# A change to a kernel

A Trainium2 kernel in raw Bass. Each change is traced through the code before it is run; then its result is given, and at the end why.

## The inputs

From the reference program:

~~~python
kernel_name = 'mk_decoder_postln_d2_seqx_r4_91c077'
~~~

The reference program's inputs, by name, type and shape:

~~~text
x: float32 [8, 256, 512]
ctx_2048: float32 [8, 256, 512]
mask_BxSxS2_ff0: float32 [8, 256, 256]
L0_attn_Wq: float32 [512, 2048]
L0_attn_Wk: float32 [512, 1024]
L0_attn_Wv: float32 [512, 1024]
L0_attn_Wg: float32 [512, 8]
L0_attn_Wc: float32 [2048, 512]
L0_attn_bc: float32 [512]
L0_ffn_w_router: float32 [512, 128]
L0_ffn_w_gate: float32 [512, 2048]
L0_ffn_w_up: float32 [512, 2048]
L0_ffn_w_down: float32 [256, 512]
L0_ffn_amplitudes: float32 [128, 8, 2]
L0_ffn_expert_scale: float32 [128]
L0_ffn_shared_w_gate: float32 [512, 512]
L0_ffn_shared_w_up: float32 [512, 512]
L0_ffn_shared_w_down: float32 [512, 512]
L1_attn_Wq: float32 [512, 512]
L1_attn_Wk: float32 [128, 512]
L1_attn_Wv: float32 [128, 512]
L1_attn_memory: float32 [128, 128]
L1_attn_memory_norm: float32 [128, 1]
L1_attn_memory_weight: float32 [1]
L1_xattn_wq: float32 [512, 512]
L1_xattn_bq: float32 [512]
L1_xattn_wk: float32 [512, 512]
L1_xattn_bk: float32 [512]
L1_xattn_wv: float32 [512, 512]
L1_xattn_bv: float32 [512]
L1_xattn_wo: float32 [512, 512]
L1_xattn_bo: float32 [512]
L1_ffn_router_w: float32 [8, 512]
L1_ffn_down_w: float32 [8, 16, 512]
L1_ffn_up_w: float32 [8, 512, 16]
~~~

## The kernel

This version passes the check below. Parts that the changes do not touch are left out, as marked.

~~~python
from contextlib import ExitStack
import numpy as np
import concourse.bass as bass
from concourse import mybir
F32 = mybir.dt.float32
F32R = mybir.dt.float32r
BF16 = mybir.dt.bfloat16
I32 = mybir.dt.int32
ALU = mybir.AluOpType
ACTF = mybir.ActivationFunctionType
AX = mybir.AxisListType
NT = 16
NP = 4
KC = 4
MAGIC = 12582912.0
NEG = -1.0e30
class Queue:
    def __init__(self, sem):
        self.sem, self.n, self.ops, self.seen, self.last = sem, 0, [], {}, None
    def wait(self, *tokens):
        for t in tokens:
            if t is None:
                continue
            sem, value = t
            if self.seen.get(sem.name, 0) < value:
                self.seen[sem.name] = value
                self.ops.append(["wait", (sem, value), {}, None])
    def put(self, name, *a, **k):
        self.ops.append([name, a, k, None])
        self.last = self.ops[-1]
    def mark(self):
        if self.last is None:
            return None
        if self.last[3] is None:
            self.n += 1
            self.last[3] = (self.sem, 1, self.n)
        return (self.sem, self.last[3][2])
    def step(self):
        t = self.mark()
        self.wait(t)
        return t
# ... lines 42 to 52 left out
    def take(self, n=1):
        starts = [b for b in range(0, 8, n) if not any(self.busy[b:b + n])]
        b = min(starts, key=lambda s: (n == 1 and not self.busy[s ^ 1], max(self.age[s:s + n])))
        for i in range(b, b + n):
            self.busy[i] = True
            self.pe.wait(*self.free[i])
        return b
    def give(self, b, n, *tokens):
        self.clock += 1
        for i in range(b, b + n):
            self.busy[i], self.free[i], self.age[i] = False, tokens, self.clock
def decoder(nc, d, out):
    ctx = ExitStack()
    with ctx:
        sems = [0]
        def sem(name):
            return ctx.enter_context(nc.semaphore(name))
        PE, ACT, DVE, POOL, SP = (Queue(sem(n)) for n in ("s_pe", "s_act", "s_dve", "s_pool", "s_sp"))
        QS = (PE, ACT, DVE, POOL)
        PS = ctx.enter_context(nc.psum_tensor("PS", [128, 8, 512], F32))
        banks = Banks(PE)
        def load(dst, src, after=()):
            SP.wait(*after)
            sems[0] += 1
            s = sem(f"s_d{sems[0]}")
            SP.put("dma", dst, src)
            SP.last[3] = (s, 16, 16)
            return (s, 16)
# ... lines 81 to 87 left out
        xN = tensor(ctx, "xN", [128, NT, 512])
# ... lines 89 to 91 left out
        idF = tensor(ctx, "idF", [128, 128])
# ... lines 93 to 95 left out
        st = tensor(ctx, "st", [128, 4, 6])
# ... lines 97 to 101 left out
        tx = [None] * NT
# ... lines 103 to 112 left out
        t_const = POOL.mark()
        def split(dh, dl, src, *after, lo=None):
            ACT.wait(*after)
            ACT.put("activation", dh, src, ACTF.Copy)
            th = ACT.mark()
            q = lo or DVE
            q.wait(th, *after)
            q.put("tensor_tensor", dl, src, dh.bitcast(F32), ALU.subtract)
            return th, q.mark()
        def mm3(o, s, m, first, last, pick_s, pick_m):
            sh, sl = s
            mh, ml = m
            for i, (a, b) in enumerate(((sh, mh), (sh, ml), (sl, mh))):
                PE.put("matmul", o, pick_s(a), pick_m(b), start=first and i == 0, stop=last and i == 2)
        def norm_parts(tiles):
            n = len(tiles)
            def stats():
                for i, t in enumerate(tiles):
                    DVE.wait(tx[t])
                    DVE.put("bn_stats", st[:, i, :], xN[:, t, :])
                DVE.step()
                for i, t in enumerate(tiles):
                    DVE.put("bn_aggr", mv[:, i, :], st[:, i, :])
                DVE.step()
                DVE.put("tensor_scalar", nv[:, 0:n], mv[:, 0:n, 1], 1e-5, None, ALU.add)
                DVE.step()
            def seed():
                DVE.put("tensor_scalar", ny[:, 0:n].bitcast(I32), nv[:, 0:n].bitcast(I32), -0.5, float(0x5f3759df),
                        ALU.mult, ALU.add)
                DVE.step()
                newton(2)
            def newton(times):
                for _ in range(times):
# ... lines 146 to 150 left out
                    DVE.put("scalar_tensor_tensor", out=ny[:, 0:n], in0=nb[:, 0:n], scalar=1.5, in1=ny[:, 0:n],
                            op0=ALU.add, op1=ALU.mult)
                    DVE.step()
            def apply(q):
                q.wait(DVE.mark())
                for i, t in enumerate(tiles):
                    q.put("tensor_scalar", xN[:, t, :], xN[:, t, :], mv[:, i, 0:1], ny[:, i:i + 1],
                          ALU.subtract, ALU.mult)
                    tx[t] = q.mark()
                return tx[t]
# ... lines 161 to 185 left out
        def add_to_x(t, src, *after):
            DVE.wait(tx[t], *after)
            DVE.put("tensor_tensor", xN[:, t, :], src, xN[:, t, :], ALU.add)
            tx[t] = DVE.mark()
            return tx[t]
        def turn(tiles, kc):
            b = banks.take()
            PE.wait(t_const)
            for i, t in enumerate(tiles):
                PE.wait(tx[t])
                PE.put("transpose", PS[:, b, i * 128:(i + 1) * 128], xN[:, t, kc * 128:(kc + 1) * 128], idF[:, :])
            return b, PE.mark()
        def turn_split(p, tX, XH, XL):
            toks = []
            for kc in range(KC):
                b, t = turn(range(4 * p, 4 * p + 4), kc)
                c = slice(512 * p, 512 * p + 512)
                th, tl = split(XH[:, kc, c], XL[:, kc, c], PS[:, b, :], t)
                banks.give(b, 1, tl)
                toks += [th, tl]
            tX[p] = toks
        def drive(J, prep, s1, rows, st, pv, pv_at, fins, pv_lag=2, lead=15):
            acts = {}
            def at(slot, order, f, *a):
                acts.setdefault(slot, []).append((order, len(acts), f, a))
            for j in range(J):
                base = 8 * j
                for i, f in enumerate(prep(j)):
                    at(base - lead + i, 6 + i, f)
                for u, o in enumerate((0, 0, 1, 2, 2, 3, 4, 4)):
                    at(base - 8 + o, 0 if u in (0, 2, 3, 5, 6) else 2, s1, j, u)
                at(base - 3, 4, rows, j)
                for u in range(8):
                    at(base + u, 1, st, j, u)
                for g, u in enumerate(pv_at):
# ... lines 221 to 227 left out
        def sends(key, pairs, *after):
# ... lines 229 to 232 left out
            for dst, src in pairs:
                SP.put("dma", dst, src)
# ... lines 235 to 237 left out
        def add_pool(t, cols, src, *after):
            POOL.wait(tx[t], *after)
            POOL.put("tensor_tensor", xN[:, t, cols], src, xN[:, t, cols], ALU.add)
            tx[t] = POOL.mark()
            return tx[t]
        def turn_batch(j, XH, XL, done, *after):
            s = {}
            def high():
                b = s["b"] = banks.take(2)
                PE.wait(t_const, tx[2 * j], tx[2 * j + 1])
                for k in range(4):
                    for i in (0, 1):
                        PE.put("transpose", PS[:, b + k // 2, 256 * (k % 2) + 128 * i:256 * (k % 2) + 128 * i + 128],
                               xN[:, 2 * j + i, k * 128:k * 128 + 128], idF[:, :])
                s["v"] = PS[:, b:b + 2, :].rearrange("p k (a n) -> p (k a) n", a=2)
                ACT.wait(PE.mark(), *after)
                ACT.put("activation", XH[:, :, :], s["v"], ACTF.Copy)
                s["t"] = ACT.mark()
            def low():
                DVE.wait(s["t"], *after)
                DVE.put("tensor_tensor", XL[:, :, :], s["v"], XH[:, :, :].bitcast(F32), ALU.subtract)
# ... lines 259 to 262 left out
        def stack_q(key, z, QH, QL, *after):
            return sends(key, [(z[32 * r:32 * r + 32, :, :].rearrange("r (m i) t -> r i m t", i=4)[:, i, :, :].bitcast(F32),
                                s[32 * i:32 * i + 32, :, :].bitcast(F32))
                               for r, s in enumerate((QH, QH, QL)) for i in range(4)], *after)
        def maxima(key, M, mh, ml, z, t, *after):
            b = banks.take()
            PE.wait(t, t_const)
            for q in (0, 1):
                PE.put("transpose", PS[0:16, b, 128 * q:128 * q + 128], M[:, q, :], idF[:, :])
# ... lines 272 to 281 left out
            row_room.append(r)
            t1 = sends((key, "w"), [(r[i], s[:, :].bitcast(F32)) for i, s in enumerate((mh, ml))], th, tl)
# ... lines 284 to 289 left out
        def quotient32(nT, dT, rc, oN, *after):
            b1 = banks.take()
            b = banks.take(2)
            PE.wait(*after)
            for q in (0, 1):
                PE.put("transpose", PS[:, b1, 128 * q:128 * q + 128], dT[:, 128 * q:128 * q + 128], idF[:, :])
            for q in (0, 1):
                for g in range(4):
                    PE.put("transpose", PS[:, b + q, 128 * g:128 * g + 128], nT[:, g, 128 * q:128 * q + 128], idF[:, :])
            tp = PE.mark()
            DVE.wait(tp, *after)
            DVE.put("reciprocal", rc[:, :, :, 0].rearrange("p q (g i) -> p q i g", g=4),
                    PS[:, b1, 0:256].rearrange("p (q i r) -> p q i r", q=2, i=4)[:, :, :, 0:4])
            t = DVE.step()
            banks.give(b1, 1, t)
# ... lines 305 to 309 left out
        with ExitStack() as ph:
            W = lambda name, shape, dt=F32: tensor(ph, name, shape, dt)
            XH, XL = W("aXH", [128, KC, 2048], F32R), W("aXL", [128, KC, 2048], F32R)
            gQK, gV, gC = W("gQK", [128, KC, 384]), W("gV", [128, KC, 256]), W("gC", [128, 2, 512])
            QKH, QKL = W("QKH", [128, KC, 384], F32R), W("QKL", [128, KC, 384], F32R)
            VH, VL = W("VH", [128, KC, 256], F32R), W("VL", [128, KC, 256], F32R)
            CH, CL = W("CH", [128, 2, 512], F32R), W("CL", [128, 2, 512], F32R)
            V = W("V", [128, NT, 2, 130])
            qk = W("qk", [128, 3, 512])
# ... lines 319 to 321 left out
            aT = W("aT", [128, 2, 2, 384])
            yN = W("yN", [128, 2, 2, 2, 128])
            yH, yL = W("yH", [128, 2, 512], F32R), W("yL", [128, 2, 512], F32R)
            lg, lz, l1 = W("lg", [128, NT * 8]), W("lz", [128, NT * 8]), W("l1", [128, NT * 8])
            wg, wgH, wgL = W("wg", [128, KC, 8]), W("wgH", [128, KC, 8], F32R), W("wgL", [128, KC, 8], F32R)
            MSK, UT, DM = W("MSK", [128, 128]), W("UT", [128, 256]), W("DM", [128, 2, 128])
            bc = W("bc", [128, 512])
            nr, nr2 = W("nr", [128, 2, 2, 1]), W("nr2", [128, 2, 2, 1])
            xst = [V[:, 0:8, :, :].rearrange("p a b c -> p (a b c)")[:, 0:2048].rearrange("p (k n) -> p k n", k=4),
# ... lines 331 to 345 stand in the diff
            POOL.step()
            POOL.put("affine_select", out=MSK[:, :], in_=MSK[:, :], compare_op=ALU.is_gt, fill=0.0, base=0,
                     pattern=[[-1, 128]], channel_multiplier=1)
            POOL.put("affine_select", out=UT[:, 0:128], in_=UT[:, 0:128], compare_op=ALU.is_ge, fill=0.0, base=0,
                     pattern=[[1, 128]], channel_multiplier=-1)
# ... lines 351 to 364 stand in the diff
            t = DVE.step()
            banks.give(b, 1, t)
            ACT.wait(t)
            ACT.put("activation", l1[:, :], lz[:, :], ACTF.Abs)
            ACT.step()
# ... lines 370 to 376 left out
            DVE.wait(*tX[2], *tX[3])
            DVE.put("memset", V[:, :, :, 128:129], 1.0)
            t_ones = DVE.mark()
            t_w = {"qk": None, "v": None, "c": None}
            def weights_qk(t, *after):
                ACT.wait(*after)
                POOL.wait(*after)
                t_w["qk"] = split(QKH[:, :, :], QKL[:, :, :], gQK[:, :, :], t, lo=POOL)
            def weights_v(t, *after):
                ACT.wait(*after)
                POOL.wait(*after)
                t_w["v"] = split(VH[:, :, :], VL[:, :, :], gV[:, :, :], t, lo=POOL)
            def weights_c(t, *after):
# ... lines 390 to 404 stand in the diff
            tq, tE, ta, ty, tyT = {}, {}, {}, {}, {}
            SC = 128.0 ** -0.5
            def stage_a(n):
                g, p = steps[n]
                c = slice(512 * p, 512 * p + 512)
                toks, tA = [], []
                for j in (0, 1):
# ... lines 412 to 416 left out
                    tA.append(POOL.mark())
                for m in range(3):
                    b = banks.take()
                    PE.wait(*t_w["qk"], *tX[p])
                    for kc in range(KC):
                        mm3(PS[:, b, :], (QKH, QKL), (XH, XL), kc == 0, kc == KC - 1,
# ... lines 423 to 426 left out
                    if q is ACT:
                        q.put("activation", qk[:, m, :], PS[:, b, :], ACTF.Copy)
                    else:
                        q.put("tensor_copy", qk[:, m, :], PS[:, b, :])
                    toks.append(q.mark())
# ... lines 432 to 435 left out
                for j in (0, 1):
# ... lines 437 to 452 left out
                    texp.append(t)
                for j in (0, 1):
# ... lines 455 to 457 left out
                    tE[n].append(POOL.mark())
            def stage_b(n):
                ta[n] = []
                for j in (0, 1):
                    b = banks.take(2)
                    PE.wait(*tq[n])
                    for h in (0, 1):
                        q0 = 256 * j
                        PE.put("matmul", PS[:, b + h, 0:256], qk[:, 2, q0:q0 + 128], qk[:, h, q0:q0 + 256],
                               start=True, stop=True)
                        PE.put("matmul", PS[:, b + h, 256:384], qk[:, 2, q0 + 128:q0 + 256], qk[:, h, q0 + 128:q0 + 256],
# ... lines 469 to 476 left out
                    DVE.put("tensor_tensor", aT[:, j, :, :], sq[:, :, :],
# ... lines 478 to 481 left out
                    ta[n].append(t)
            def stage_v(g, *after):
                for t in range(NT):
                    b = banks.take()
                    PE.wait(*t_w["v"], *tX[t // 4])
                    for kc in range(KC):
                        mm3(PS[:, b, 0:256], (XH, XL), (VH, VL), kc == 0, kc == KC - 1,
# ... lines 489 to 499 left out
            def stage_c(n):
                g, p = steps[n]
                ty[n] = []
                for j in (0, 1):
# ... lines 504 to 507 left out
                    for h in (0, 1):
                        PE.put("matmul", PS[:, b, 130 * h:130 * h + 129], aT[:, j, h, 0:128], v0, start=True, stop=True,
                               skip_group_check=True)
                    for h in (0, 1):
                        PE.put("matmul", PS[:, b + 1, 130 * h:130 * h + 129], aT[:, j, h, 128:256], v0,
                               start=True, stop=False, skip_group_check=True)
                        PE.put("matmul", PS[:, b + 1, 130 * h:130 * h + 129], aT[:, j, h, 256:384], v1,
# ... lines 515 to 519 left out
                    DVE.put("tensor_scalar", nr[:, :, :, :], y[:, :, :, 128:129], 1e-6, None, ALU.add)
# ... lines 521 to 527 left out
                    ty[n].append(t)
            def stage_d(n):
                tyT[n] = []
                for h in (0, 1):
                    b = banks.take()
                    for i in range(4):
                        j, tt = i // 2, i % 2
                        PE.wait(ty[n][j])
                        PE.put("transpose", PS[:, b, 128 * i:128 * i + 128], yN[:, j, tt, h, :], idF[:, :])
# ... lines 537 to 540 left out
                    th, tl = split(yH[:, h, :], yL[:, h, :], PS[:, b, :], t)
                    banks.give(b, 1, tl)
                    tyT[n] += [th, tl]
            def stage_e(n):
                g, p = steps[n]
                for i in range(4):
                    b = banks.take()
                    PE.wait(*tyT[n], *t_w["c"])
                    for h in (0, 1):
                        mm3(PS[:, b, :], (yH, yL), (CH, CL), h == 0, h == 1,
# ... lines 551 to 556 left out
            N = len(steps)
            for n in range(N + 2):
                if n < N:
                    g, p = steps[n]
                    stage_a(n)
# ... lines 562 to 567 stand in the diff
                    if p2 == NP - 1 and g2 + 1 < 8:
                        t = load(gC[:, :, :], d["Wc"][g2 + 1], after=t_w["c"])
                        weights_c(t, S["Er"])
                if 1 <= n <= N:
                    stage_c(n - 1)
                if n < N:
                    if p == 0 and g % 2 == 0:
                        stage_v(g, *S["C"])
                        if g + 2 < 8:
                            tv = PE.mark()
                            t = load(gV[:, :, :], d["Wv"][g // 2 + 1], after=t_w["v"])
# ... lines 579 to 583 left out
        with ExitStack() as ph:
# ... lines 585 to 587 left out
            ks = [W(f"cks{i}", [98, 16, 256], F32R) for i in range(3)]
# ... lines 589 to 605 left out
            POOL.put("memset", NGf[:, :], 0.0)
            POOL.step()
            POOL.put("affine_select", out=NGf[:, :], in_=NGf[:, :], compare_op=ALU.is_ge, fill=NEG, base=0,
                     pattern=[[0, 2], [1, 128]], channel_multiplier=-1)
# ... lines 610 to 618 stand in the diff
            def prep(j):
                z = j % 3
                def loads():
                    T["V", j] = sends(("cV", z), [(V[z][:, :, :], d["c"][:, 2 * j:2 * j + 2, :])], T.get(("pv", j - 3)))
                    for c in (0, 1):
                        T["kr", c] = sends(("ckr", c), [(kr[c][32 * r:32 * r + 32, :, :],
                                                        d["cS"][:, 8 * c:8 * c + 8, 256 * j:256 * j + 256])
                                                       for r in range(3)], *tkr[c])
                def stack(*toks):
                    T["q", j] = stack_q(("cq", z), qs[z], QH, QL, *toks, T.get(("st", j - 3)))
                def turned(i):
# ... lines 630 to 635 stand in the diff
                    ACT.put("activation", ks[z][0:96, h, :], kr[c][:, :, :], ACTF.Copy)
                    th = ACT.mark()
                    POOL.wait(th, T["kr", c], POOL.mark())
                    POOL.put("tensor_tensor", ks[z][32:64, h, :], kr[c][32:64, :, :], ks[z][32:64, h, :].bitcast(F32),
                             ALU.subtract)
# ... lines 641 to 647 stand in the diff
                PE.wait(T["q", j], *T["k", j, u // 4], t_ng)
                for a in (0, 1):
                    h = 2 * u + a
                    for q in (0, 1):
                        PE.put("matmul", PS[:, b + a, 256 * q:256 * q + 256], qs[z][0:96, h, 128 * q:128 * q + 128],
                               ks[z][0:96, h, :], start=True, stop=True, skip_group_check=True)
# ... lines 654 to 658 left out
                T["s", j] = DVE.mark()
                banks.give(b, 2, T["s", j])
            def rows(j):
                T["m", j], T["r", j] = maxima(("cr", 0), M[j % 2], mh, ml, qs[j % 3], T["s", j], T.get(("r", j - 1)),
                                              T.get(("st", j - 3)))
# ... lines 664 to 670 stand in the diff
                           start=True, stop=True, skip_group_check=True)
                    PE.put("matmul", PS[:, b + a, 256:512], ks[z][0:98, h, 0:128], qs[z][0:98, h, :],
                           start=False, stop=True, skip_group_check=True)
                    PE.put("matmul", PS[:, b + a, 128:384], idB[:, :], NGT[:, :],
                           start=False, stop=True, skip_group_check=True)
                t = PE.mark()
                T["st", j] = t
# ... lines 678 to 712 left out
        with ExitStack() as ph:
            W = lambda name, shape, dt=F32: tensor(ph, name, shape, dt)
            XH, XL = W("bXH", [128, KC, 2048], F32R), W("bXL", [128, KC, 2048], F32R)
# ... lines 716 to 718 left out
            mixed = W("mixed", [128, NT, 256])
            s1 = [W(f"s1{i}", [128, 512]) for i in range(2)]
            s2 = [W(f"s2{i}", [128, 512]) for i in range(2)]
            cf = W("cf", [128, NT, 8])
# ... lines 723 to 726 left out
            tX = [None] * NP
            ta_ = load(am[:, :, :], d["amp"])
            te_ = load(es[:, :], d["es"].rearrange("(n a) -> n a", a=1))
            tr_ = load(sg[1][:, :, 0:128], d["wr"])
            t0_ = load(sg[0][:, :, :], d["gu"][0])
# ... lines 732 to 734 left out
            DVE.put("tensor_reduce", am2[:, :], am[:, :, :], AX.X, ALU.add)
            DVE.step()
            DVE.put("tensor_reduce", ms[:, :], am2[:, :], AX.X, ALU.add)
            DVE.step()
            DVE.put("tensor_scalar", ms[:, :], ms[:, :], 1e-8, None, ALU.add)
# ... lines 740 to 751 left out
            tr = split(rH[:, :, :], rL[:, :, :], sg[1][:, :, 0:128], tr_)
            tcT, tlT = None, None
            tgate = {}
            def route(p):
                nonlocal tlT
                b = banks.take()
                PE.wait(*tr, *tX[p])
                for kc in range(KC):
                    mm3(PS[:, b, :], (rH, rL), (XH, XL), kc == 0, kc == KC - 1,
# ... lines 761 to 766 left out
            def choose(p, t):
# ... lines 768 to 770 left out
                for i in range(4):
                    PE.put("transpose", PS[:, b, 128 * i:128 * i + 128], lT[:, i, :], idF[:, :])
# ... lines 773 to 786 left out
                DVE.put("tensor_reduce", rs[:, :, 0], w[:, :, :], AX.X, ALU.add)
# ... lines 788 to 795 left out
                DVE.put("tensor_reduce", rz[:, :, 0], v8[:, :, 0:4], AX.X, ALU.add)
                DVE.step()
                DVE.put("memset", v8[:, :, 4:8], -1.0)
                DVE.put("tensor_scalar", rz[:, :, :], rz[:, :, :], 1e-8, None, ALU.add)
# ... lines 800 to 807 left out
            def coefficients(p):
# ... lines 809 to 813 left out
                for i in range(4):
                    PE.put("transpose", PS[:, b, 128 * i:128 * i + 128], w[:, i, :], idF[:, :])
# ... lines 816 to 835 left out
            ts1, ts2, tmx = [None, None], [None, None], [None] * NT
            def fetch(k):
                name, i = names[k]
                src = d[name] if i is None else d[name][i]
                tl_[k] = load(sg[k % 2][:, :, :], src, after=tw[k - 2] if k >= 2 else tr)
            def split_w(k):
                ACT.wait(tdone[k - 2] if k >= 2 else t_router if k else None)
                POOL.wait(tdone[k - 2] if k >= 2 else t_router if k else None)
                tw[k] = split(WH[k % 2][:, :, :], WL[k % 2][:, :, :], sg[k % 2][:, :, :], tl_[k], lo=POOL)
            n = 0
            def tile(k, t):
                nonlocal n
                b = banks.take()
                PE.wait(*tw[k], *tX[t // 4])
                for kc in range(KC):
                    mm3(PS[:, b, :], (XH, XL), (WH[k % 2], WL[k % 2]), kc == 0, kc == KC - 1,
# ... lines 852 to 949 left out
            def turned(t):
                z = t % 2
                b = banks.take(2)
                PE.wait(hs[t], tmx[t])
                for c in range(2):
                    PE.put("transpose", PS[:, b, 128 * c:128 * c + 128], mixed[:, t, 128 * c:128 * c + 128], idF[:, :])
                for c in range(4):
                    PE.put("transpose", PS[:, b + 1, 128 * c:128 * c + 128], s2[z][:, 128 * c:128 * c + 128], idF[:, :])
                tm = PE.mark()
                ts2[z] = tm
                ACT.wait(tT)
                DVE.wait(tT)
                toks = [*split(tH[:, 0:2, :], tL[:, 0:2, :], PS[:, b, 0:256].rearrange("p (a c) -> p a c", a=2), tm)]
                toks += split(tH[:, 2:6, :], tL[:, 2:6, :], PS[:, b + 1, :].rearrange("p (a c) -> p a c", a=4), tm)
                banks.give(b, 2, *toks)
                return toks
# ... lines 966 to 973 left out
        with ExitStack() as ph:
# ... lines 975 to 978 left out
            XH = [W(f"aXH{i}", [128, KC, 256], F32R) for i in range(2)]
            XL = [W(f"aXL{i}", [128, KC, 256], F32R) for i in range(2)]
# ... lines 981 to 985 left out
            ks = [W(f"aks{i}", [98, 8, 256], F32R) for i in range(2)]
# ... lines 987 to 1001 left out
            t_on = {}
# ... lines 1003 to 1026 left out
            def prep(j):
                bt, mp, z, y = j // 2, j % 2, j % 3, (j // 2) % 2
                def turned(i):
                    if i == 0:
                        T["tb"] = turn_batch(bt, XH[y], XL[y], lambda *t: T.update({("X", bt): t}), T.get(("xu", bt - 2)))
                    T["tb"][i]()
# ... lines 1033 to 1040 left out
                def keys():
                    b = banks.take()
                    t = project((4, 5), b)
                    ACT.wait(t, T.get(("kr", bt - 1)))
                    DVE.wait(t, T.get(("kr", bt - 1)))
                    th, tl = split(KH[:, :], KL[:, :], PS[:, b, 0:256], t)
                    DVE.wait(T.get("vt"))
                    DVE.put("tensor_copy", vT[:, :], PS[:, b, 256:512])
                    T["vT"] = DVE.mark()
                    banks.give(b, 1, T["vT"])
                    t = sends(("aw", 2), [(zk[bt, i], s[:, :].bitcast(F32)) for i, s in enumerate((KH, KL))], th, tl)
                    T["kr", bt] = sends(("ak", y), [(ks[y][16 * r:16 * r + 16, :, :].bitcast(F32),
                                                    zk[bt, i].rearrange("(h r) t -> r h t", r=16))
                                                   for r, i in enumerate((0, 1, 0))],
                                        t, T.get(("st", 2 * bt - 3)), t_on["k", y])
                def values():
# ... lines 1057 to 1061 left out
                    ACT.wait(T["vt"], t_on["v", y], T.get(("pv", 2 * bt - 3)))
# ... lines 1063 to 1066 left out
                def queries():
                    b = banks.take()
                    t = project((2 * mp, 2 * mp + 1), b)
                    src = PS[:, b, :].rearrange("p (a n) -> p a n", a=2)
# ... lines 1071 to 1162 left out
            def fin(j):
# ... lines 1164 to 1166 left out
                for q in (0, 1):
                    for a in (0, 1):
                        for g in (0, 1):
                            PE.put("transpose", PS[:, b + q, 256 * a + 128 * g:256 * a + 128 * g + 128],
                                   nT[:, g, 256 * a + 128 * q:256 * a + 128 * q + 128], idF[:, :])
# ... lines 1172 to 1188 left out
        with ExitStack() as both:
# ... lines 1190 to 1195 left out
            zkH = nc.dram_tensor("zkH", (32, 16, 2048), F32, kind="Internal").ap()
            zkL = nc.dram_tensor("zkL", (32, 16, 2048), F32, kind="Internal").ap()
# ... lines 1198 to 1201 left out
            def quantise(n, src, s_out, *after):
                DVE.wait(*after)
                DVE.put("tensor_reduce", s_out, src, AX.X, ALU.max, apply_absolute_value=True)
# ... lines 1205 to 1210 left out
                DVE.put("tensor_scalar", qtmp[:, :], src, sr[:, n:n + 1], 127.0, ALU.mult, ALU.min)
                DVE.step()
                DVE.put("tensor_scalar", qtmp[:, :], qtmp[:, :], -127.0, MAGIC, ALU.max, ALU.add)
# ... lines 1214 to 1217 left out
            def spread(n, dst_of, t, *after):
                b = banks.take()
                PE.wait(t, t_const)
# ... lines 1221 to 1230 left out
            with ExitStack() as ph:
# ... lines 1232 to 1236 left out
                XH = [W(f"xXH{i}", [128, KC, 512], F32R) for i in range(2)]
                XL = [W(f"xXL{i}", [128, KC, 512], F32R) for i in range(2)]
# ... lines 1239 to 1242 left out
                tk_ = load(wst[0][:, :, :], d["xwk"])
                tv_ = load(wst[1][:, :, :], d["xwv"])
                tb = [load(t_[:, :], d[n_]) for t_, n_ in ((bq, "bq"), (bk, "bk"))]
                tb += [load(t_[:, :], d[n_].rearrange("(a n) -> a n", a=1).broadcast_to([128, 512]))
                       for t_, n_ in ((bvB, "bv"), (boB, "bo"))]
                twk = split(WKH[:, :, :], WKL[:, :, :], wst[0][:, :, :], tk_)
                twv = split(WVH[:, :, :], WVL[:, :, :], wst[1][:, :, :], tv_, lo=POOL)
                free = [twk, twv]
                def context(p):
                    z = p % 2
                    t = load(wst[z][:, :, :], d["cT"][:, :, 512 * p:512 * p + 512], after=free[z])
                    ACT.wait(T.get(("xu", p - 2)))
                    DVE.wait(T.get(("xu", p - 2)))
                    T["X", p] = free[z] = split(XH[z][:, :, :], XL[z][:, :, :], wst[z][:, :, :], t)
                context(0)
                tq_ = [load(wq[0][:, :, :], d["xwq"]), load(wq[1][:, :, :], d["xwo"])]
# ... lines 1259 to 1263 left out
                def weight(i):
                    w_, s_ = ((qw, sw), (ow, so))[i // 4]
                    o = i % 4
                    t_qw.append((quantise(0, wq[i // 4][:, o, :], s_[:, o:o + 1], tq_[i // 4]),
                                 w_[:, :, 128 * o:128 * o + 128]))
                n = 0
                for p in range(NP):
                    z = p % 2
                    for m in range(4):
                        b = banks.take()
                        PE.wait(*twk, *T["X", p])
                        for kc in range(KC):
                            mm3(PS[:, b, :], (WKH, WKL), (XH[z], XL[z]), kc == 0, kc == KC - 1,
# ... lines 1277 to 1281 left out
                        DVE.put("scalar_tensor_tensor", out=KL[:, m, :], in0=PS[:, b, :], scalar=bk[:, m:m + 1],
                                in1=KH[:, m, :].bitcast(F32), op0=ALU.add, op1=ALU.subtract)
                        tl = DVE.mark()
                        banks.give(b, 1, tl)
                    T["z", p] = sends(("zk", p), [(zz.rearrange("r (m i) t -> i r m t", i=4)[i, :, :, 512 * p:512 * p + 512],
                                                   s[32 * i:32 * i + 32, :, :].bitcast(F32))
                                                  for zz, s in ((zkH, KH), (zkL, KL)) for i in range(4)], th, tl)
                    for i in range(4):
                        b = banks.take()
                        PE.wait(*twv)
                        for kc in range(KC):
                            mm3(PS[:, b, :], (XH[z], XL[z]), (WVH, WVL), kc == 0, kc == KC - 1,
                                lambda a: a[:, kc, 128 * i:128 * i + 128], lambda a: a[:, kc, :])
                        DVE.wait(PE.mark(), tb[2], T.get(("v", 4 * p + i - 2)))
                        DVE.put("tensor_tensor", vs[:, i % 2, :], PS[:, b, :], bvB[:, :], ALU.add)
# ... lines 1297 to 1305 left out
                    if p + 2 < NP:
# ... lines 1307 to 1309 left out
                for o in range(4):
                    DVE.wait(PE.mark())
                    DVE.put("tensor_scalar", dg[:, 0, :], idF[:, :], so[:, o:o + 1], None, ALU.mult)
# ... lines 1313 to 1319 left out
                SP.wait(*[T["z", p] for p in range(NP)], *[T["v", i] for i in (14, 15)])
                for q in QS:
                    q.wait(T["z", NP - 1], T["v", 14], T["v", 15])
                fence()
            with ExitStack() as ph:
# ... lines 1325 to 1327 left out
                ks = [W(f"xks{i}", [98, 16, 256], F32R) for i in range(3)]
# ... lines 1329 to 1343 left out
                t_on = []
                for z in range(3):
                    POOL.put("memset", ks[z][96:98, :, :].bitcast(F32), 1.0)
                    t_on.append(POOL.step())
                ACT.put("activation", idR[:, :], idF[:, :], ACTF.Copy)
                t_id = ACT.mark()
                def prep(j):
                    z, y, c = j % 3, j % 2, slice(256 * j, 256 * j + 256)
# ... lines 1352 to 1358 stand in the diff
                                           T.get(("s", j - 2)))
                    def q_in(i):
                        T["qi", i] = quantise(i, xN[:, 2 * j + i, :], sx[:, i:i + 1], tx[2 * j + i], T.get(("dq", j - 1)))
                    def q_turn():
                        b = banks.take()
                        for i in (0, 1):
                            T["sx"] = spread(i, qxT[:, :, 128 * i:128 * i + 128], T["qi", i], T.get(("qp", j - 1)))
                            DVE.wait(T.get(("dq", j - 1)))
                            DVE.put("tensor_scalar", dg[:, i, :], idF[:, :], sx[:, i:i + 1], None, ALU.mult)
# ... lines 1368 to 1393 left out
                    def q_out_():
# ... lines 1395 to 1403 left out
                        T["q", j] = stack_q(("xq", z), qs[z], QH, QL, th, POOL.mark(), T.get(("st", j - 3)))
                    def masks():
                        T["V", j] = sends(("xV", y), [(V[y][:, :, :], zv[:, 2 * j:2 * j + 2, :])], T.get(("pv", j - 2)))
                        ACT.wait(T.get(("st", j - 2)))
                        POOL.wait(T.get(("st", j - 2)), T["mr", j])
                        T["mT", j] = split(mH[y][:, :, :], mL[y][:, :, :], mr[:, :, :], T["mr", j], lo=POOL)
                        if j < 7:
                            T["mr", j + 1] = sends(("xmr", 0), [(mr[:, :, :], d["maskT"][:, 2 * j + 2:2 * j + 4, :])],
                                                   *T["mT", j])
                    return [lambda: q_in(0), lambda: q_in(1), lambda: (loads(), q_turn()), project, q_out_], masks
                def s1(j, u):
# ... lines 1415 to 1417 left out
                    for a in (0, 1):
                        for q in (0, 1):
                            PE.put("matmul", PS[:, b + a, 256 * q:256 * q + 256],
                                   qs[z][0:96, 2 * u + a, 128 * q:128 * q + 128], ks[z][0:96, 2 * u + a, :],
                                   start=True, stop=True, skip_group_check=True)
                    DVE.wait(PE.mark(), T.get(("m", j - 2)), T["mk", j])
                    for a in (0, 1):
                        for q in (0, 1):
                            s = PS[:, b + a, 256 * q:256 * q + 256]
                            DVE.put("tensor_tensor_reduce", out=s, in0=s, in1=mk[j % 2][:, q, :], scale=1.0,
                                    scalar=-3.0e38, op0=ALU.add, op1=ALU.max,
                                    accum_out=M[j % 2][:, q, 2 * u + a:2 * u + a + 1])
                    T["s", j] = DVE.mark()
                    banks.give(b, 2, T["s", j])
                def rows(j):
                    T["m", j], T["r", j] = maxima(("xr", 0), M[j % 2], mh, ml, qs[j % 3], T["s", j],
                                                  T.get(("r", j - 1)), T.get(("st", j - 3)))
                    masks_of[j]()
# ... lines 1436 to 1442 stand in the diff
                            PE.put("matmul", PS[:, b + a, 256 * kt:256 * kt + 256],
                                   ks[z][0:98, h, 128 * kt:128 * kt + 128], qs[z][0:98, h, :],
                                   start=kt == 0, stop=True, skip_group_check=True)
                        for s in (mH, mL):
                            PE.put("matmul", PS[:, b + a, :], idR[:, :],
# ... lines 1448 to 1450 left out
                    T["st", j] = t
# ... lines 1452 to 1494 left out
                def out_(j):
                    bb = [banks.take() for i in (0, 1)]
                    for i in (0, 1):
# ... lines 1498 to 1509 left out
                        POOL.put("tensor_tensor", flat(i), flat(i), boB[:, :], ALU.add)
# ... lines 1511 to 1519 left out
        with ExitStack() as ph:
            W = lambda name, shape, dt=F32: tensor(ph, name, shape, dt)
            XH, XL = W("fXH", [128, KC, 2048], F32R), W("fXL", [128, KC, 2048], F32R)
# ... lines 1523 to 1526 left out
            gt, pq = W("gt", [128, NT, 8]), W("fpq", [128, NT, 8])
            rm, v8 = W("frm", [128, NT, 1]), W("fv8", [128, NT, 8])
            lT = [W(f"flT{i}", [8, 512]) for i in range(2)]
            gT = W("gT", [8, NP, 512])
            gB = [W(f"gB{i}", [128, 512]) for i in range(2)]
            ha = W("ha", [128, NP, 512])
            aH = [W(f"aH{i}", [128, 512], F32R) for i in range(2)]
            aL = [W(f"aL{i}", [128, 512], F32R) for i in range(2)]
            tX = [None] * NP
            t1 = load(wst[:, :, :], d["fw"])
            t2 = load(ust[:, :], d["fu"])
            tw = split(WH[:, :, :], WL[:, :, :], wst[:, :, :], t1)
            tu_ = split(UH[:, :], UL[:, :], ust[:, :], t2)
# ... lines 1540 to 1549 left out
            def turned_logits(p):
                PE.wait(tl8[p])
                for i in range(4):
                    PE.put("transpose", PS[:, bl, 32 * p + 8 * i:32 * p + 8 * i + 8], lT[p % 2][:, 128 * i:128 * i + 128],
                           idF[0:8, 0:8])
                tlT[p % 2] = PE.mark()
            turn_split(0, tX, XH, XL)
            for p in range(NP):
                c = slice(512 * p, 512 * p + 512)
                if p + 1 < NP:
                    turn_split(p + 1, tX, XH, XL)
                b = banks.take()
                PE.wait(*tw, *tX[p])
                for kc in range(KC):
                    mm3(PS[0:8, b, :], (WH, WL), (XH, XL), kc == 0, kc == KC - 1,
# ... lines 1565 to 1567 left out
                tl8.append(DVE.mark())
                banks.give(b, 1, tl8[-1])
                b = banks.take()
                for kc in range(KC):
                    mm3(PS[:, b, :], (WH, WL), (XH, XL), kc == 0, kc == KC - 1,
# ... lines 1573 to 1575 left out
                tha.append(ACT.mark())
                banks.give(b, 1, tha[-1])
                turned_logits(p)
            lgt = PS[:, bl, 0:128].rearrange("p (a c) -> p a c", a=NT)
# ... lines 1580 to 1582 left out
            DVE.put("tensor_tensor", gt[:, :, :], lgt, rm[:, :, :].broadcast_to([128, NT, 8]), ALU.subtract)
# ... lines 1584 to 1588 left out
            DVE.put("tensor_reduce", rm[:, :, 0], gt[:, :, :], AX.X, ALU.add)
# ... lines 1590 to 1592 left out
            DVE.put("tensor_tensor", gt[:, :, :], gt[:, :, :], rm[:, :, :].broadcast_to([128, NT, 8]), ALU.mult)
            DVE.step()
            for i in range(NT):
# ... lines 1596 to 1599 left out
            for i in range(NT):
# ... lines 1601 to 1606 left out
            def gates(p):
                b = banks.take()
                PE.wait(t_gate)
                for i in range(4):
                    PE.put("transpose", PS[0:8, b, 128 * i:128 * i + 128], gt[:, 4 * p + i, :], idF[:, :])
# ... lines 1612 to 1616 left out
            def weighted(p):
# ... lines 1618 to 1627 left out
                th, tl = split(aH[z][:, :], aL[z][:, :], gB[z][:, :], t)
                ta_[p] = tl
                tG[p] = (th, tl)
            def outputs(p):
                z = p % 2
                for i in range(4):
                    b = banks.take()
                    PE.wait(*tG[p], *tu_)
                    mm3(PS[:, b, :], (aH[z], aL[z]), (UH, UL), True, True,
# ... lines 1637 to 1688 left out
        "Wv": _np.stack([tiles(wv[:, 256 * g:256 * g + 256]) for g in range(4)]),
# ... lines 1690 to 1716 left out
~~~

## The check

Each version is built for the chip and then run in the instruction-level simulator with its race detector on. The run must end, and the outputs must be finite and agree with the reference within bounds. A version can fail by a data race, a semaphore race, a deadlock, NaN or inf, wrong values, a read of memory that it has not written, or a refusal by the build. The simulator fills memory that was never written with NaN and refuses most reads of bytes that still belong to an earlier tile. The race detector takes semaphore waits and drains, with what follows from them, as order. Queue order serves between TensorE's matmuls and transposes, except in the row-tile case below; on another engine it does not order a compute instruction's write after an earlier compute instruction's read, whatever the distance. It also counts as data races, when nothing orders them, two engines on one PSUM bank and 32-partition quadrant, reads included; two matmuls from different row tiles of one tiling mode into one bank and quadrant; and two Pool instructions in which different Q7 cores both read or both write the same 16 partitions, the cores being counted from each operand's start partition. A wait on an engine's compute instruction covers its earlier compute instructions. Most reads of SBUF or PSUM bytes last written under another tensor's name are refused, padding included.

## Change 1, to the kernel above

~~~diff
--- before.py
+++ after.py
@@ -331,15 +331,24 @@
                    V[:, 8:16, :, :].rearrange("p a b c -> p (a b c)")[:, 0:2048].rearrange("p (k n) -> p k n", k=4)]
             tX = [None] * NP
             t_wg = load(wg[:, :, :], d["Wg"])
+            tg = split(wgH[:, :, :], wgL[:, :, :], wg[:, :, :], t_wg)
             for p in range(NP):
                 t = load(xst[p % 2], d["xT"][:, :, 512 * p:512 * p + 512], after=tX[p - 2] if p >= 2 else ())
                 if p == 0:
                     t_qk = load(gQK[:, :, :], d["Wqk"][0])
-                    t_v = load(gV[:, :, :], d["Wv"][0])
                 c = slice(512 * p, 512 * p + 512)
                 tX[p] = list(split(XH[:, :, c], XL[:, :, c], xst[p % 2], t))
+                if p == 0:
+                    tqk0 = split(QKH[:, :, :], QKL[:, :, :], gQK[:, :, :], t_qk)
+            t_v = load(gV[:, :, :], d["Wv"][0])
             t_c = load(gC[:, :, :], d["Wc"][0])
             t_bc = load(bc[:, :], d["bc"].rearrange("(a n) -> a n", a=1).broadcast_to([128, 512]))
+            def residual(p):
+                t = load(xN[:, 4 * p:4 * p + 4, :], d["x"][:, 4 * p:4 * p + 4, :])
+                for i in range(4 * p, 4 * p + 4):
+                    POOL.wait(t, t_bc)
+                    POOL.put("tensor_tensor", xN[:, i, :], xN[:, i, :], bc[:, :], ALU.add)
+                    tx[i] = POOL.mark()
             POOL.put("memset", MSK[:, :], 1.0)
             POOL.put("memset", UT[:, :], 1.0)
             POOL.put("memset", DM[:, :, :], 1.0)
@@ -351,14 +360,24 @@
             POOL.put("affine_select", out=DM[:, :, :], in_=DM[:, :, :], compare_op=ALU.is_ge, fill=0.0, base=0,
                      pattern=[[0, 2], [1, 128]], channel_multiplier=-1)
             t_msk = POOL.step()
-            tg = split(wgH[:, :, :], wgL[:, :, :], wg[:, :, :], t_wg)
-            b = banks.take()
-            PE.wait(*tg)
-            for t in range(NT):
-                PE.wait(*tX[t // 4])
+            b, tgl = banks.take(), []
+            PE.wait(*tg, t_const)
+            for p in range(NP):
+                b1 = banks.take()
+                PE.wait(*tX[p])
                 for kc in range(KC):
-                    mm3(PS[:, b, 8 * t:8 * t + 8], (XH, XL), (wgH, wgL), kc == 0, kc == KC - 1,
-                        lambda a: a[:, kc, 128 * t:128 * t + 128], lambda a: a[:, kc, :])
+                    mm3(PS[0:8, b1, :], (wgH, wgL), (XH, XL), kc == 0, kc == KC - 1,
+                        lambda a: a[:, kc, :], lambda a: a[:, kc, 512 * p:512 * p + 512])
+                DVE.wait(PE.mark(), *tgl[p - 1:p])
+                DVE.put("tensor_copy", aT[0:8, p % 2, 0, :], PS[0:8, b1, 0:384])
+                DVE.put("tensor_copy", aT[0:8, p % 2, 1, 0:128], PS[0:8, b1, 384:512])
+                t = DVE.mark()
+                banks.give(b1, 1, t)
+                PE.wait(t)
+                for i in range(4):
+                    src = aT[0:8, p % 2, 0, 128 * i:128 * i + 128] if i < 3 else aT[0:8, p % 2, 1, 0:128]
+                    PE.put("transpose", PS[:, b, 32 * p + 8 * i:32 * p + 8 * i + 8], src, idF[0:8, 0:8])
+                tgl.append(PE.mark())
             t = PE.mark()
             DVE.wait(t)
             DVE.put("tensor_scalar", lz[:, :], PS[:, b, 0:128], 6.906768, None, ALU.add)
@@ -390,15 +409,9 @@
                 ACT.wait(*after)
                 POOL.wait(*after)
                 t_w["c"] = split(CH[:, :, :], CL[:, :, :], gC[:, :, :], t, lo=POOL)
-            t_w["qk"] = split(QKH[:, :, :], QKL[:, :, :], gQK[:, :, :], t_qk)
+            t_w["qk"] = tqk0
             weights_v(t_v)
             weights_c(t_c)
-            for p in range(NP):
-                t = load(xN[:, 4 * p:4 * p + 4, :], d["x"][:, 4 * p:4 * p + 4, :])
-                for i in range(4 * p, 4 * p + 4):
-                    POOL.wait(t, t_bc)
-                    POOL.put("tensor_tensor", xN[:, i, :], xN[:, i, :], bc[:, :], ALU.add)
-                    tx[i] = POOL.mark()
             S = {"qkb": None, "B": None, "E": None, "C": [None, None], "D": None, "Er": None, "yN": [None, None],
                  "A": [None, None], "Ebuf": [None, None], "Lr": [None, None], "V": None}
             steps = [(g, p) for g in range(8) for p in range(NP)]
@@ -562,6 +575,8 @@
                     if p == NP - 1 and g + 1 < 8:
                         t = load(gQK[:, :, :], d["Wqk"][g + 1], after=t_w["qk"])
                         weights_qk(t, S["qkb"])
+                if n < NP:
+                    residual(n)
                 if 2 <= n:
                     stage_e(n - 2)
                     g2, p2 = steps[n - 2]
@@ -610,9 +625,6 @@
             POOL.step()
             POOL.put("tensor_copy", NGT[:, :], NGf[:, :])
             t_ng = POOL.step()
-            for z in range(3):
-                POOL.put("memset", ks[z][96:98, :, :].bitcast(F32), 1.0)
-                t_on = POOL.step()
             SC2 = 32.0 ** -0.5
             T = {}
             tkr = [(), ()]
@@ -630,6 +642,9 @@
                     if i == 0:
                         T["tb"] = turn_batch(j, QH, QL, stack, T.get(("q", j - 1)))
                     T["tb"][i]()
+                def ones():
+                    POOL.put("memset", ks[z][96:98, :, :].bitcast(F32), 1.0)
+                    T["on", z] = POOL.step()
                 def keys(c):
                     h = slice(8 * c, 8 * c + 8)
                     ACT.wait(T["kr", c], T.get(("st", j - 3)))
@@ -641,7 +656,7 @@
                     tl = POOL.step()
                     tkr[c] = (th, tl)
                     T["k", j, c] = (th, tl)
-                return [loads, lambda: turned(0), lambda: turned(1), lambda: keys(0), lambda: keys(1)]
+                return [loads, lambda: turned(0), lambda: turned(1), lambda: keys(0), lambda: keys(1)] + ([ones] if j < 3 else [])
             def s1(j, u):
                 z = j % 3
                 b = banks.take(2)
@@ -664,7 +679,7 @@
             def stt(j, u):
                 z = j % 3
                 b = banks.take(2)
-                PE.wait(T["r", j], t_on)
+                PE.wait(T["r", j], T["on", z])
                 for a in (0, 1):
                     h = 2 * u + a
                     PE.put("matmul", PS[:, b + a, 0:256], ks[z][0:98, h, 128:256], qs[z][0:98, h, :],
@@ -1352,7 +1367,7 @@
                     def loads():
                         p = j // 2
                         T["k", j] = sends(("xk", z), [(ks[z][32 * r:32 * r + 32, :, :].bitcast(F32), s[:, :, c])
-                                                      for r, s in enumerate((zkH, zkL, zkH))], T.get(("st", j - 3)), t_on[z])
+                                                      for r, s in enumerate((zkH, zkL, zkH))], T.get(("st", j - 3)))
                         if j == 0:
                             T["mr", 0] = sends(("xmr", 0), [(mr[:, :, :], d["maskT"][:, 0:2, :])])
                         T["mk", j] = sends(("xmk", y), [(mk[y][:, :, :], d["mask"][:, 2 * j:2 * j + 2, :])],
@@ -1436,7 +1451,7 @@
                 def stt(j, u):
                     z = j % 3
                     b = banks.take(2)
-                    PE.wait(T["r", j], *T["mT", j], t_id)
+                    PE.wait(T["r", j], *T["mT", j], t_id, t_on[z])
                     for a in (0, 1):
                         h = 2 * u + a
                         for kt in (0, 1):
~~~

### Trace

1. The diff, hunk by hunk.
- Hunk 1: the `wg` split moves up; the `gQK` split moves into the p == 0 trip as `tqk0`; the `gV` load moves behind the loop; the `xN` load and `bc` add become `residual(p)`.
- Hunk 2: gate logits are computed as [8, 512] in a new bank `b1`, copied into `aT[0:8]`, and transposed into bank `b`.
- Hunk 3: `t_w["qk"] = tqk0`; the residual loop goes.
- Hunk 4: `residual(n)` runs for n < 4 in the step loop.
- Hunks 5 to 7: in the phase with `cks`, the memsets of `ks[z][96:98]` move from setup into `ones()`, an extra prep item for j < 3; `stt` waits on `T["on", z]`.
- Hunks 8 and 9: in the phase with `xks`, the key DMA drops `t_on[z]`; `stt` on PE gains it.

2. Hunk 1, queue order. SP issues `wg`, x0, `gQK`, x1, then x2 behind `tX[0]` and x3 behind `tX[1]`, then `gV`, `gC`, `bc`. ACT issues wg high (waits `t_wg`), X0 high, QK high (waits `t_qk`), X1 high and so on. DVE issues the lows in the same order. Could early consumption cause a cycle? Every token passed to `wait` comes from an operation already put, so the wait graph follows Python order and has no cycle. Each load has its own semaphore from `sem(f"s_d{...}")`, and the number of loads is unchanged. `QKH`, `QKL`, `wgH` and `wgL` have no earlier user in this phase. Staging slot 0 is reloaded at p = 2 after both halves in `tX[0]`. Closed.

3. Hunk 2, the matmul. `mm3(PS[0:8, b1, :], (wgH, wgL), (XH, XL), ...)` has stationary [128, 8] and moving [128, 512], with output [8, 512] fp32, which is exactly one 2 KiB bank. The terms are wH·XH, wH·XL and wL·XH, while the old order was XH·wH, XH·wL, XL·wH. The set of products is the same, so precision is kept. `PE.wait(*tg, t_const)` covers the gate weights and `idF`, and `PE.wait(*tX[p])` covers both halves of X.

4. Hunk 2, banks. `b` is held. The key in `take` prefers a bank whose partner is busy, so `b1` is `b ^ 1` on each trip. On trip p DVE reads `b1`, then `banks.give(b1, 1, t)` and `PE.wait(t)`. The next `take` waits on the same token, so PE does not enter `b1` while DVE reads it. Does DVE touch `b` early? The first DVE read of `b` follows `DVE.wait(t)` with t from the last transpose. No pair of engines meets in a bank.

5. Hunk 2, `aT` slots.
- p = 0: `tgl[-1:0]` is empty; slot 0 is written. PE waits on the mark of the second copy, which covers the first.
- p = 1: `tgl[0:1]` is waited on; slot 1 is written.
- p = 2: `tgl[1:2]` is waited on; PE's mark for p = 1 covers its p = 0 reads, so slot 0 may be overwritten. That PE mark itself waited on DVE's p = 0 copy, which also orders the write after the write.
- p = 3: `tgl[2:3]` covers slot 1.
The two copies write columns 0..383 of row 0 and 0..127 of row 1. Sources i = 0, 1, 2 are [0:128], [128:256], [256:384] of row 0, and i = 3 is row 1's [0:128]. Only written bytes under the name `aT` are read.

6. Hunk 2, transposes. Input [8, 128] with `idF[0:8, 0:8]` gives [128, 8]. The column is 32p + 8i = 8(4p + i), the old `8 * t`; the last is 120..127, so `PS[:, b, 0:128]` is full. All start at partition 0, so no second row tile writes the bank. The fp32 transposes write distinct columns. Could one clear `has_written` under another? Per the Trainium skill's PSUM page, `first_mm` clears bits and not data; no matmul accumulates in `b` afterwards, so the values stand.

7. Does `stage_b(0)` overwrite `aT` while PE still reads it? Its writer is `DVE.put("tensor_tensor", aT[:, j, :, :], ...)`. DVE passed the wait on the final transpose before computing `lz`, so every PE read has ended. In `stage_c`, `aT` is read over all 128 partitions after that write. Closed.

8. Hunks 1, 3 and 4, residual. `steps[n]` is (0, n) for n = 0..3. `residual(0)` is put at n = 0 and `residual(3)` at n = 3. `stage_e(n - 2)` first runs at n = 2 for p = 0, and p = 3 comes at n = 5. In trip n = 2, `residual(2)` stands before `stage_e(0)`, whose tiles 0..3 already have `tx`. Each Pool add waits `t` and `t_bc`, works in place on its own tile, and marks it. The printed helpers that add to `xN` wait `tx[t]`. Lines 551 to 556, the end of `stage_e`, are left out.

9. Residual next to its neighbours. At n = 3 SP first has `load(gQK..., after=t_w["qk"])`, and `t_w["qk"]` is `tqk0`, long finished. Pool then holds a wait for `S["qkb"]` ahead of the residual add, a token from an earlier stage. Nothing in that chain needs `tx[12..15]`, which is first needed at n = 5. The adds start at partition 0 on 128 partitions, so each core keeps its native 16. Closed.

10. Hunks 5 to 7, schedule. With the printed default lead of 15, the items for j sit at slots 8j - 15 + i, and `ones` is i = 5. It lands at -10, -2 and 6 for j = 0, 1, 2, while `stt(j, 0)` is at 0, 8 and 16. The key `T["on", z]` therefore exists before it is read, with margin even for a shorter lead. `z` is bound inside `prep(j)`. For j = 3, z = 0 reuses the token of j = 0; the printed writers of `ks` in later trips stay in rows 0..95. The call of `drive` is left out.

11. Do the consumers before `stt` need the ones? `s1` reads `ks[z][0:96, h, :]` only. `stt` reads 0:98 and now waits `T["on", z]`, after `s1` has waited `T["k", j, ...]`. No never-written row is read.

12. Pool cores: `memset` on `[96:98]` is served by core 0 counted from its start, while a 128-partition Pool write gives 96..111 to core 6. Is the preceding Pool instruction complete? The previous prep item `keys(1)` ends in `tl = POOL.step()`, one slot earlier at order 10. For j = 0, slot -10 precedes every `s1`. For j = 1, `rows(0)` runs at slot -3 with order 4, before `keys(1)`. For j = 2, slot 6 holds `stt(0, 6)` and perhaps a pv item first. The printed part of `stt` is PE only, but its end and pv are left out. An unsynchronised Pool write there would be a race; no printed line shows one. `ones` itself ends in `POOL.step()`, which protects what follows.

13. Hunk 8. The key DMA writes `ks[z]` rows 0..95 and the memset rows 96..97, so the two need no mutual order. The dropped token also held SP behind Pool after the phase change. Could SP now write into memory the previous phase still reads? The body of `fence` is left out. Other phases issue first DMAs with no tokens: `load(am...)`, `load(wst[:, :, :], d["fw"])`, and `sends(("cV", z), ...)` with a `None` token. These indicate that the boundary itself holds SP, though the body is unseen. The DRAM sources are covered by `SP.wait(*[T["z", p] ...])` before the boundary.

14. Hunk 9. `PE.wait(..., t_id, t_on[z])` gates the 98-row reads in `stt`. `s1` again uses 0:96 and depends on `T["k", j]`. Both origins of the 98 rows in `ks` are waited on.

15. Weighing. No definite fault was found. The riskiest new access is the gate path's reuse of `aT[0:8]`, closed by `DVE.wait(PE.mark(), *tgl[p - 1:p])` and the later `DVE.wait(t)`. Residual doubt lies in unseen Pool work just before `ones` at j = 2 and in `fence` for SP; either would give a data race. The forecast is that the version passes.

Verdict before the run: it passes the check (chance of passing: 86 in 100).

### Result

The version passed the check.

## Why change 1 passed

A near version failed with a data race:

~~~text
RaceCondition: Single-core race (core 0)
READ(idF) without proper synchronization with prior op WRITE(idF) which is Pool instruction #9, but this READ is only synchronized with Pool instructions through #4.
Prior Instruction I-22157 :  PL TensorScalarAffineSelect out=[dt.float32@idF_set:[[128, 128], [1, 128]]] in=[R[Pool_val_1065353216_22158], dt.float32@idF_set:[[128, 128], [1, 128]]] base=0 pattern=[[-1, 128]] channel_multiplier=1 compare_op=AluOpType.not_equal fill_value=nan  update:S[s_pool]++1
[cut]
~~~

From that version to this one:

~~~diff
--- before.py
+++ after.py
@@ -362,5 +362,5 @@
             t_msk = POOL.step()
             b, tgl = banks.take(), []
-            PE.wait(*tg)
+            PE.wait(*tg, t_const)
             for p in range(NP):
                 b1 = banks.take()
~~~

The gate path used to be matmuls alone, which need no identity. It now issues `PE.put("transpose", PS[:, b, 32 * p + 8 * i:32 * p + 8 * i + 8], src, idF[0:8, 0:8])`, so PE reads `idF` near the start of the kernel. Pool writes `idF`. The other waits ahead of these transposes carry no such order: `tg` and `tX[p]` come from `split` with its default `lo`, so they are ACT and DVE tokens, and `t` is the DVE copy's mark.

What orders the read is `PE.wait(*tg, t_const)`, where `t_const = POOL.mark()` is taken after the constants are written. PE issues that wait before all four trips, so it covers all 16 gate transposes.

The near version has `PE.wait(*tg)` and differs in nothing else. Its message reports a read of `idF` against Pool instruction #9, the affine_select I-22157, while the reader is synchronised with Pool only through #4. The reader is not named; likely it is the first gate transpose. The rule, from the stated check and the message, is that a read on one engine of another engine's write needs a semaphore wait that reaches that write. The Trainium skill's overview likewise says the engines run in parallel and synchronise only through semaphores. A chip run of either version is not run.

The trace in hindsight. The forecast was right. Step 3 decided it: "`PE.wait(*tg, t_const)` covers the gate weights and `idF`". Step 15 then named the reuse of `aT[0:8]` as the riskiest access; the near run puts the fault at `idF` instead.

Step 1 miscounts. It says "Hunks 5 to 7" and "Hunks 8 and 9", but the diff has ten hunks: the `ones` change spans 5 to 8, and the last two are 9 and 10. The headings in steps 10 ("Hunks 5 to 7"), 13 ("Hunk 8") and 14 ("Hunk 9") carry the same slip; no finding rests on it.

Steps 8, 12 and 13 left doubts on unprinted lines: the end of `stage_e`, Pool work before `ones` at j = 2, and the body of `fence`. The pass settles these for the simulator's check only.

To carry over. When a change puts a PE transpose where only matmuls stood, check that PE has already waited on the Pool token of the identity it reads; tokens from ACT and DVE splits do not supply that order here.
